# A change to a kernel

A Trainium2 kernel in raw Bass for eight cores. Each change is traced through the code before it is run; then its result is given, and at the end why.

## The inputs

From the reference program:

~~~python
kernel_name = 'mk_prb_d1_jaxref_1024_2c8306'
def setup_inputs(seed: int = 0):
    np.random.seed(seed)
    _w = jnp.asarray
    def _L0_attn_setup():
        import jax, jax.numpy as jnp
        import numpy as np
        B, T, E = (2, 2048, 1024)
        H, DH = (16, 64)
        DKV = 256
        DR = 32
        def _rope(x):
            d = x.shape[-1]
            t = x.shape[-2]
            half = d // 2
            inv = 1.0 / 10000.0 ** (jnp.arange(half, dtype=jnp.float32) / half)
            ang = jnp.arange(t, dtype=jnp.float32)[:, None] * inv[None, :]
            cos, sin = (jnp.cos(ang), jnp.sin(ang))
            x1, x2 = (x[..., :half], x[..., half:])
            return jnp.concatenate([x1 * cos - x2 * sin, x2 * cos + x1 * sin], axis=-1)
        key = jax.random.key(seed)
        ks = jax.random.split(key, 9)
        s = 0.02
        return {'x': jax.random.normal(ks[0], (B, T, E), dtype=jnp.float32), 'Wq': jax.random.normal(ks[1], (E, H * DH), dtype=jnp.float32) * s, 'Wqr': jax.random.normal(ks[2], (E, H * DR), dtype=jnp.float32) * s, 'Wkr': jax.random.normal(ks[3], (E, DR), dtype=jnp.float32) * s, 'Wkvd': jax.random.normal(ks[4], (E, DKV), dtype=jnp.float32) * s, 'Wku': jax.random.normal(ks[5], (DKV, H * DH), dtype=jnp.float32) * s, 'Wvu': jax.random.normal(ks[6], (DKV, H * DH), dtype=jnp.float32) * s, 'Wo': jax.random.normal(ks[7], (E, E), dtype=jnp.float32) * s, 'lobo_log': jnp.zeros((H,), dtype=jnp.float32)}
    _L0_attn_in = _L0_attn_setup()
    def _L0_ffn_setup():
        import jax, jax.numpy as jnp
        import numpy as np
        MANT_BITS = 8
        _PWL_X = jnp.linspace(-4.0, 4.0, 33, dtype=jnp.float32)
        _PWL_Y = 0.5 * _PWL_X * (1.0 + jax.lax.erf(_PWL_X / jnp.sqrt(jnp.float32(2.0))))
        def float2fix(x, mantissa_bits):
            s = jnp.float32(2.0 ** mantissa_bits)
            q = jnp.round(x * s) / s
            return x + jax.lax.stop_gradient(q - x)
        def pwlin_gelu_basic(x, mantissa_bits_in, mantissa_bits_out):
            xq = float2fix(x, mantissa_bits_in)
            y = jnp.interp(xq, _PWL_X, _PWL_Y)
            y = jnp.where(xq > 4.0, xq, jnp.where(xq < -4.0, jnp.float32(0.0), y))
            return float2fix(y, mantissa_bits_out)
        key = jax.random.key(seed)
        k_x, k_w1, k_b1, k_w2, k_b2 = jax.random.split(key, 5)
        dim, ff_dim = (1024, 4096)
        B, S = (32, 512)
        sc1 = 1.0 / np.sqrt(dim)
        sc2 = 1.0 / np.sqrt(ff_dim)
        return {'x': jax.random.normal(k_x, (B, S, dim), dtype=jnp.float32), 'w1': jax.random.uniform(k_w1, (dim, ff_dim), jnp.float32, -sc1, sc1), 'b1': jax.random.uniform(k_b1, (ff_dim,), jnp.float32, -sc1, sc1), 'w2': jax.random.uniform(k_w2, (ff_dim, dim), jnp.float32, -sc2, sc2), 'b2': jax.random.uniform(k_b2, (dim,), jnp.float32, -sc2, sc2)}
    _L0_ffn_in = _L0_ffn_setup()
    _d = {
        "L0_attn_x": _L0_attn_in["x"],
        "L0_attn_Wq": _L0_attn_in["Wq"],
        "L0_attn_Wqr": _L0_attn_in["Wqr"],
        "L0_attn_Wkr": _L0_attn_in["Wkr"],
        "L0_attn_Wkvd": _L0_attn_in["Wkvd"],
        "L0_attn_Wku": _L0_attn_in["Wku"],
        "L0_attn_Wvu": _L0_attn_in["Wvu"],
        "L0_attn_Wo": _L0_attn_in["Wo"],
        "L0_attn_lobo_log": _L0_attn_in["lobo_log"],
        "L0_ffn_w1": _L0_ffn_in["w1"],
        "L0_ffn_b1": _L0_ffn_in["b1"],
        "L0_ffn_w2": _L0_ffn_in["w2"],
        "L0_ffn_b2": _L0_ffn_in["b2"],
    }
    _x0 = _d["L0_attn_x"]
    _d["L0_attn_x"] = jax.random.normal(jax.random.fold_in(jax.random.key(seed), 1), (4, 4096, 1024), dtype=_x0.dtype)
    del _x0
    return _d
~~~

## The kernel

This version passes the check below. Parts that the changes do not touch are left out, as marked.

~~~python
import numpy as np
import ml_dtypes
from contextlib import ExitStack
import concourse.bass as bass
import concourse.mybir as mybir
from concourse.bass_utils import run_bass_kernel_spmd
F32 = mybir.dt.float32
BF16 = mybir.dt.bfloat16
AF = mybir.ActivationFunctionType
ALU = mybir.AluOpType
AX = mybir.AxisListType
B, T, E = 4, 4096, 1024
H = 16
FF = 4096
SCALE96 = float(np.float32(1.0) / np.sqrt(np.float32(96.0), dtype=np.float32))
NEG_BIG = -1.0e20
LN_EPS = 1e-5
ROUND = 49152.0
SEG = 3145728.0
def host_tables(half):
    tiles = [2 * i + half for i in range(16)]
    order = [t for i in range(16) for t in (2 * i + half, 2 * i + 1 - half)]
# ... lines 23 to 29 left out
    cq = np.ascontiguousarray(np.tile(cos[tok_q].T, (8, 1)))
    sq = np.ascontiguousarray(np.tile(sin[tok_q].T, (8, 1)))
    ck, sk = cos[tok_k].T, sin[tok_k].T
    csk = np.ascontiguousarray(np.concatenate([ck, ck, -sk, sk], axis=0))
    q, k = np.arange(128)[:, None], np.arange(128)[None, :]
    tri = np.stack([np.where(q >= k, 0.0, NEG_BIG), np.where(k >= q, 0.0, NEG_BIG)], 1)
    tri = np.ascontiguousarray(tri.reshape(128, 256).astype(np.float32))
    i, kt = np.arange(16)[:, None], np.arange(T)[None, :] // 128
    far = np.where((kt == 2 * i + 1) & (half == 0), NEG_BIG, 0.0).astype(np.float32)
    return tiles, order, tok_q, cq, sq, csk, tri, far
def projection_orders():
    def slab(s):
        return [("lat", s, 0), ("lat", s, 1), ("kr", s, 0)]
    def block(b):
        return [("q", b, oc) for oc in range(8)] + [(k, b, g) for g in range(2) for k in ("qa", "qb")]
    slabs = [q for s in range(8) for q in slab(s)]
    blocks = [q for b in range(4) for q in block(b)]
    weights = (["kvd"] * 3 + [("wq", i) for i in range(4) for _ in range(2)]
               + ["wqr"] * 4 + [("cs", 0)] * 2 + ["rest"] * 5)
    pe, act, dve = [], [], []
    free = {"dma": 1.5, "pe": 0.0, "act": 8.0, "dve": 0.0}
    loaded = turn = done_slab = done_block = 0
    x, w, stats, std, scale, at, end, read = {}, {}, {}, {}, {}, {}, {}, {}
    def known(*times):
        return None if None in times else max(times)
    def place(step):
        return at.get(step)
    while len(pe) < 104 or len(read) < len(pe):
        options = []
        def offer(engine, ready, order, *what):
            if ready is not None:
                options.append((max(free[engine], ready + 0.08), order, engine, what))
        t = len(x)
        if t < 32:
            offer("dma", 0.0 if t < 5 else scale.get(t - 5), 1, "x", t)
        if loaded < len(weights):
            name = weights[loaded]
            hold = {"kvd": 0.0, "wqr": 0.0, "rest": read.get(("kr", 3, 0))}.get(name, 0.0)
            if name[0] == "wq":
                hold = scale.get(9 + name[1])
# ... lines 70 to 79 left out
        bank = len(pe)
        banked = 0.0
        if bank >= 8:
            banked = read.get(pe[bank - 8])
        t = sum(q[0] == "tr" for q in pe)
        if t < 32:
            freed = end.get(("kr", t // 4 - 3, 0)) if t >= 12 else 0.0
            offer("pe", known(scale.get(t), banked, freed), 0, "tr", t)
        if done_slab < 24:
            q = slabs[done_slab]
            offer("pe", known(banked, w.get("kvd"), *(read.get(("tr", i)) for i in
                                                      range(4 * q[1], 4 * q[1] + 4))), 1, "step", q)
        if done_block < 48:
            q = blocks[done_block]
            own = read.get(("tr", 8 * q[1] + 6))
            piece = w.get(("wq", q[2] // 2) if q[0] == "q" else "wqr")
            offer("pe", known(banked, own, piece), 2, "step", q)
        for n, q in enumerate(pe):
            if q in read:
                continue
            if q[0] in ("tr", "lat", "q"):
                ready = end[q]
                if q[0] == "tr" and q[1] % 2 == 1 and q[1] >= 12:
                    ready = known(ready, end.get(("kr", q[1] // 4 - 3, 0)))
                offer("act", ready, 1, "read", q)
# ... lines 105 to 110 left out
        now, _, engine, what = min(options, key=lambda o: o[:2])
# ... lines 112 to 152 left out
def width(qb, kt):
    return 512 - 128 * max(0, kt // 2 - 4 * qb)
# ... lines 155 to 157 left out
        for qb in range(4):
# ... lines 159 to 162 left out
                for kt in tiles:
                    cut.append((kt, at, width(qb, kt)))
                    at += width(qb, kt)
                out.append((h, qb, tuple(cut), tiles is block[-1]))
    return out
def score_stream(units):
    out = [("value", 0, i) for i in range(8)]
    for U, (h, qb, tiles, last) in enumerate(units):
        if U == 0 or units[U - 1][0] != h:
            first = U
            todo = [(("key", "value")[h % 2], h // 2 + 1, i) for i in range(8)] if h < H - 2 else []
        if todo and U - first >= 4 * todo[0][2] + 16 * (todo[0][2] > 3):
            out.append(todo.pop(0))
        out.append(("st", U))
    return out
def ring_items():
    def maxima(h):
        out = []
        for oi in range(16):
            for place in range((oi + 4) // 4):
                w = min(1024, 256 * (oi + 1) - 1024 * place)
                out.append(("max", h, oi, 1024 * place, w, place,
                            oi % 8 == 7 and w + 1024 * place == 256 * (oi + 1)))
        at = next(i for i, q in enumerate(out) if q[6])
        out.insert(at + 3, ("tr", h, 0))
        return out
    items = [("key", 0, i) for i in range(4)] + maxima(0)
    for h in range(H):
        own = maxima(h + 1) if h + 1 < H else []
        own.insert(2, ("tr", h, 1))
        items += own
    return items
def attention_order(units, stream, items):
    last_of = {h: max(i for i, u in enumerate(units) if u[0] == h) for h in range(H)}
    st, ex, pv, yf, rp, rd, m3, mrow, copied, gone = {}, {}, {}, {}, {}, {}, {}, {}, {}, {}
    pe, act, dve, sp = [], [], [], []
    t_pe = t_act = t_dve = t_sp = 0.0
    waiting_act, waiting_dve = [], []
    def cols(U):
        return sum(w for _, _, w in units[U][2])
# ... lines 203 to 214 left out
    def advance_sp():
        nonlocal t_sp
        while len(sp) < len(sp_plan):
            q = sp_plan[len(sp)]
            if q[0] == "m":
# ... lines 220 to 222 left out
                mrow[q[1:]] = t_sp + 2.8
                t_sp += 1.5
            elif q[0] == "k":
                if ("key",) + q[1:] not in copied:
                    return
                t_sp = max(t_sp, copied[("key",) + q[1:]]) + 1.2
                copied["keys", q[1], q[2]] = t_sp + 3.0
            elif q[0] == "y":
                if 4 * q[1] - 1 not in yf:
                    return
                t_sp = max(t_sp, yf[4 * q[1] - 1]) + 1.0
            else:
                if q[1] >= 3:
                    if last_of[q[1] - 3] not in st:
                        return
                    t_sp = max(t_sp, st[last_of[q[1] - 3]])
                t_sp += 1.8
                qh[q[1]] = t_sp + 2.0
            sp.append(q)
    def advance_act():
        nonlocal t_act
        while waiting_act:
            what, i = waiting_act[0]
            if what == "st" and stream[i][0] == "st":
                U = stream[i][1]
# ... lines 248 to 266 left out
            act.append((what, i))
            waiting_act.pop(0)
    def advance_dve():
        nonlocal t_dve
        while waiting_dve:
            what, i = waiting_dve[0]
            if what == "pv":
                t_dve = max(t_dve, pv[i] + 0.1) + 0.95
                yf[4 * units[i][0] + units[i][1]] = t_dve
            elif items[i][0] == "max":
                t_dve = max(t_dve, rp[items[i]] + 0.1) + 0.16 + 1.05e-3 * items[i][4] + 0.35 * items[i][6]
                rd[i] = t_dve
            else:
                _, h, half = items[i]
                if h >= 1 and (h - 1, half) not in mrow:
                    return
                t_dve = max(t_dve, rp[items[i]] + 0.1, mrow.get((h - 1, half), 0)) + 1.35
                rd[i] = m3[h, half] = t_dve
            dve.append((what, i))
            waiting_dve.pop(0)
    def ready_st(n):
        kind, U = stream[n][:2]
        need = [gone.get(n - 3) if n >= 3 else 0.0]
        if kind == "st":
            h, qb, tiles, _ = units[U]
            if tiles[0][0] == 0 and qb % 2 == 0:
                need.append(mrow.get((h, qb // 2)))
        elif U >= 2:
            need.append((st if kind == "key" else pv).get(last_of[2 * U - 3]))
        return None if None in need else max(need)
    def ready_ring(n):
        need = [rd.get(n - 2) if n >= 2 else 0.0]
        q = items[n]
        if q[0] == "max" and q[2] == 0:
            need += [qh.get(q[1]), copied.get(("keys", q[1] // 2, 7))]
        elif q[0] == "tr":
            if q[1] >= 1:
                need.append(mrow.get((q[1] - 1, q[2])))
            need.append(rd.get(max(i for i in range(n) if items[i][0] == "max" and items[i][6]
                                   and items[i][1:3] == (q[1], 8 * q[2] + 7))))
        return None if None in need else max(need)
    def ready_pv(v):
        h, qb, tiles, _ = units[v]
        need = [ex.get(v)]
        if tiles[0][0] == 0:
            if h or qb:
                need.append(yf.get(4 * h + qb - 1))
            need.append(copied.get(("value", h // 2, 7)))
        return None if None in need else max(need)
    nst = nring = npv = scored = 0
    while npv < len(units) or nring < len(items):
        for _ in range(4):
            advance_sp()
            advance_act()
            advance_dve()
        options = []
        if nring < len(items):
            options.append((ready_ring(nring), 0, "ring", nring))
        if nst < len(stream):
            options.append((ready_st(nst), 1, "st", nst))
        if npv < scored:
            options.append((ready_pv(npv), 2, "pv", npv))
        options = [(max(o[0] + 0.08, t_pe),) + o[1:] for o in options if o[0] is not None]
        start, _, what, i = min(options)
        t_pe = start
        if what == "st" and stream[i][0] == "st":
            U = stream[i][1]
            own = sum(kt % 2 == 0 and kt // 2 >= 4 * units[U][1] for kt, _, _ in units[U][2])
            t_pe += cols(U) / 2350 + 0.06 * own + 0.02
            st[U] = t_pe + 0.16
            waiting_act.append(("st", i))
            scored = U + 1
            nst += 1
        elif what == "st":
            t_pe += 0.48
            rp[stream[i]] = t_pe + 0.16
            waiting_act.append(("st", i))
            nst += 1
        elif what == "pv":
            t_pe += cols(i) / 128 * 0.031 + 0.02
            pv[i] = t_pe + 0.16
            if units[i][3]:
                waiting_dve.append(("pv", i))
            npv += 1
        else:
# ... lines 352 to 355 left out
            rp[q] = t_pe + 0.16
            (waiting_act if q[0] == "key" else waiting_dve).append(("ring", i))
            nring += 1
        pe.append((what, i))
    for _ in range(4):
# ... lines 361 to 364 left out
def ring_counts(items):
    seen, out = {}, []
    for q in items:
        seen[q[0]] = seen.get(q[0], 0) + 1
        out.append(seen[q[0]])
    return out
def build_program(nc):
    def din(name, shape):
        return nc.dram_tensor(name, shape, F32, kind="ExternalInput").ap()
# ... lines 374 to 381 left out
    outd = nc.dram_tensor("out", [E, 2048], F32, kind="ExternalOutput").ap()
    w1bf = nc.dram_tensor("w1bf", [FF, E], BF16, kind="Internal").ap()
    w2bf = nc.dram_tensor("w2bf", [FF, E], BF16, kind="Internal").ap()
    wobf = nc.dram_tensor("wobf", [E, E], BF16, kind="Internal").ap()
    rsd = nc.dram_tensor("rsd", [T, 512], F32, kind="Internal").ap()
    keep = ExitStack()
    def sem(name):
        return keep.enter_context(nc.semaphore(name))
    s_bar, s_cst, s_wat = sem("bar"), sem("cst"), sem("wat")
    s_xin = [sem(f"xin{i}") for i in range(5)]
    s_tabq = [sem(f"tabq{i}") for i in range(2)]
    s_tabk = [sem(f"tabk{i}") for i in range(3)]
    s_ln, s_vh, s_pmm, s_pa, s_pd = sem("ln"), sem("vh"), sem("pmm"), sem("pa"), sem("pd")
    s_var, s_std, s_wqrt, s_wkt = sem("var"), sem("std"), sem("wqrt"), sem("wkt")
    s_wqt = [sem(f"wqt{i}") for i in range(4)]
    s_ini, s_qh, s_mrow = sem("ini"), [sem("qh0"), sem("qh1")], sem("mrow")
    s_st, s_ex, s_pv, s_yf = sem("st"), sem("ex"), sem("pv"), sem("yf")
    s_rp, s_mx, s_kev, s_mxf, s_m3 = (sem("rp"), sem("mx"), sem("kev"), sem("mxf"),
                                      sem("m3"))
    s_kv, s_kd = sem("kvproj"), sem("kdma")
    s_ytr, s_wf, s_row, s_vr = sem("ytr"), sem("wf"), sem("row"), sem("vr")
    s_ka, s_c = sem("ka"), sem("ctab")
    s_w1 = [sem(f"w1l{i}") for i in range(6)]
    s_w2 = [sem(f"w2l{i}") for i in range(6)]
    s_wo, s_xt, s_rl = sem("wol"), [sem("xt0"), sem("xt1")], [sem("rl0"), sem("rl1")]
    s_rs, s_os = [sem("rs0"), sem("rs1")], [sem("os0"), sem("os1")]
    s_hmm, s_f, s_g, s_hq = sem("hmm"), sem("fev"), sem("gel"), sem("hq")
    s_rnd, s_seg, s_v3, s_v4, s_v5, s_v6 = (sem("rnd"), sem("seg"), sem("v3"), sem("v4"),
                                            sem("v5"), sem("v6"))
    s_out, s_oev, s_oa, s_b1 = sem("outm"), sem("oev"), sem("oa"), sem("b1")
    def sb(stack, name, shape, dt):
        return stack.enter_context(nc.sbuf_tensor(name, shape, dt))
    XNQ = sb(keep, "xnTq", [128, 8, 2048], BF16)
    QC = sb(keep, "qc", [128, 8, 2048], BF16)
# ... lines 416 to 421 left out
    PS = keep.enter_context(nc.psum_tensor("ps", [128, 4096], F32))
    with ExitStack() as pa:
        latent = sb(pa, "latent", [128, 2, T], BF16)
        QR = sb(pa, "qr", [128, 2, 2, 2048], BF16)
        KR = sb(pa, "kr", [128, T], BF16)
        wku = sb(pa, "wku_sb", [128, 2, E], BF16)
        wvu = sb(pa, "wvu_sb", [128, 2, E], BF16)
        with ExitStack() as p:
            xtile = sb(p, "xtile", [128, 5, E], F32)
            xnt = sb(p, "xnt", [128, 5, E], BF16)
            st = sb(p, "bnst", [128, 2, 2, 6], F32)
            mv = sb(p, "bnmv", [128, 5, 4], F32)
            SLAB = sb(p, "slab", [128, 3, 8, 256], BF16)
            WKVD = sb(p, "wkvd_sb", [128, 8, 256], BF16)
            WKR = sb(p, "wkr_sb", [128, 8, 64], BF16)
            WQ = sb(p, "wq_sb", [128, 8, 1024], BF16)
            WQR = sb(p, "wqr_sb", [128, 8, 512], BF16)
            CQ, SQ = sb(p, "cq_sb", [128, 2, 512], F32), sb(p, "sq_sb", [128, 2, 512], F32)
            CSK = sb(p, "csk_sb", [64, 3, 512], F32)
            RT = sb(p, "ropetmp", [128, 4, 512], F32)
        with ExitStack() as a:
            KA = sb(a, "ka", [128, 4, T], BF16)
            VA = sb(a, "va", [128, 2, 32, 130], BF16)
            QH = sb(a, "qh", [128, 3, 2048], BF16)
            ET = sb(a, "et", [128, 7, 512], BF16)
            KS = sb(a, "kstage", [128, 2048], BF16)
            YT = sb(a, "ytok", [128, 2, 16, 128], BF16)
            MX = sb(a, "mx", [128, 16, 4], F32)
            MF = sb(a, "mf", [128, 2, 8], F32)
            M3 = sb(a, "m3", [8, 2, 3, 128], BF16)
            MR = sb(a, "mr", [8, 128], F32)
            RY = sb(a, "ry", [128, 2, 4, 2], F32)
            W1C = sb(a, "w1c", [128, 6, 8, 128], BF16)
    with ExitStack() as f:
        HQ0 = sb(f, "hq0", [128, 32, 512], BF16)
        WO = sb(f, "wo_sb", [128, 8, 1024], BF16)
        W2C = sb(f, "w2c", [128, 6, 8, 128], BF16)
        T1 = sb(f, "t1", [128, 3, 1024], F32)
        T2 = sb(f, "t2", [128, 2, 1024], F32)
        G0 = sb(f, "g0", [128, 2, 1024], F32)
        G1 = sb(f, "g1", [128, 2, 1024], F32)
        XT = sb(f, "xts", [128, 2, 512], F32)
        RL = sb(f, "rl", [128, 2, 512], F32)
        OT = sb(f, "ot", [128, 512], F32)
        OS = sb(f, "os", [128, 2, 512], F32)
    HQ = [HQ0[:], QC[:].rearrange("p a b -> p (a b)").rearrange("p (c t) -> p c t", t=512)]
    PSTEPS, ACT_FIRST, DVE_FIRST = projection_orders()
    BY_ACT = [i for what, i in ACT_FIRST if what == "read"]
    BY_DVE = [i for what, i in DVE_FIRST if what == "read"]
    def step(*q):
        return PSTEPS.index(q) + 1
    def read_by_act(*q):
        return BY_ACT.index(PSTEPS.index(q)) + 1
    def read_by_dve(*q):
        return BY_DVE.index(PSTEPS.index(("qa",) + q[1:] if q[0] == "qb" else q)) + 1
    UNITS = score_units()
    RING = ring_items()
    STREAM = score_stream(UNITS)
    PE_ORDER, ACT_ORDER, DVE_ORDER, _ = attention_order(UNITS, STREAM, RING)
    COUNT = ring_counts(RING)
    COPIED = [(RING if what == "ring" else STREAM)[i] for what, i in ACT_ORDER
              if what == "ring" or STREAM[i][0] != "st"]
    PASSED = [q for q in STREAM if q[0] != "st"]
    def pbank(n):
        return PS[:, (n % 8) * 512:(n % 8) * 512 + 512]
    YB = PS[:, 0:260].rearrange("p (t c) -> p t c", c=65)
    def passage(n):
        return PS[:, 512 + (n % 3) * 512:1024 + (n % 3) * 512]
    def weights(U):
        return ET[:, U % 7, :]
    def slot(n):
        return PS[:, 2048 + (n % 2) * 1024:3072 + (n % 2) * 1024]
    def last_unit(h):
        return sum(q[0] <= h for q in UNITS)
    def stage_end(e, stage):
        e.sem_inc(s_bar, 1)
        e.wait_ge(s_bar, 5 * stage)
    def copied(kind, pair, part):
        return COPIED.index((kind, pair, part)) + 1
    def sp_program(e):
        def load_x(t):
            e.dma_start(out=xtile[:, t % 5, :], in_=xbd[t * 128:(t + 1) * 128, :]
                        ).then_inc(s_xin[t % 5], 16)
        for t in range(32):
            if t >= 5:
                e.wait_ge(s_ln, t - 4)
            load_x(t)
        for i in range(5):
            e.wait_ge(s_xin[i], 16 * len(range(i, 32, 5)))
        stage_end(e, 1)
        def load_q(h):
            d = QH[:, h % 3, :]
            r = (h % 8) * 16
            e.dma_start(out=d[0:64, :], in_=QC[(h % 2) * 64:(h % 2) * 64 + 64, h // 2, :]
                        ).then_inc(s_qh[h % 2], 16)
            for part in range(2):
                e.dma_start(out=d[64 + 16 * part:80 + 16 * part, :],
                            in_=QR[r:r + 16, part, h // 8, :]).then_inc(s_qh[h % 2], 16)
        def load_max(h, half):
            e.wait_ge(s_m3, 2 * h + half + 1)
            for i in range(3):
                e.dma_start(
                    out=QH[112 + i:113 + i, h % 3, half * 1024:half * 1024 + 1024
                           ].rearrange("p (t c) -> p t c", c=128),
                    in_=M3[:, half, i, :]).then_inc(s_mrow, 16)
        def load_keys(pair, half):
            e.wait_ge(s_kev, copied("key", pair, 4 * half + 3))
            if pair >= 2:
                e.wait_ge(s_st, last_unit(2 * pair - 3))
            c = slice(half * 2048, half * 2048 + 2048)
            for hh in range(2):
                e.dma_start(out=KA[0:64, (2 * pair + hh) % 4, c],
                            in_=KS[64 * hh:64 * hh + 64, :]).then_inc(s_kd, 16)
        load_q(0)
        load_q(1)
        load_max(0, 0)
        for h in range(H):
# ... lines 539 to 548 left out
            if h % 2 == 0 and h >= 2:
                pair = h // 2 - 1
                e.wait_ge(s_yf, 4 * h)
                e.dma_start(out=QC[:, pair, :].rearrange("p (k c) -> p k c", c=128),
                            in_=YT[:, pair % 2, :, :], transpose=True).then_inc(s_ytr, 16)
        e.wait_ge(s_yf, 4 * H)
        e.dma_start(out=QC[:, 7, :].rearrange("p (k c) -> p k c", c=128),
                    in_=YT[:, 1, :, :], transpose=True).then_inc(s_ytr, 16)
        e.wait_ge(s_ytr, 128)
        for i in range(2):
            e.wait_ge(s_qh[i], 384)
        e.wait_ge(s_mrow, 1536)
        e.wait_ge(s_kd, 448)
        def load_w1(tg, fc):
            n = tg * 32 + fc
            if n >= 6:
                e.wait_ge(s_hmm, n - 5)
            e.dma_start(out=W1C[:, n % 6, :, :].rearrange("p a b -> p (a b)"),
                        in_=w1bf[fc * 128:(fc + 1) * 128, :]).then_inc(s_w1[n % 6], 16)
        def load_w2(tg, j):
            n = tg * 32 + j
            if n >= 6:
                e.wait_ge(s_oa, n - 5)
            e.dma_start(out=W2C[:, n % 6, :, :].rearrange("p a b -> p (a b)"),
                        in_=w2bf[j * 128:(j + 1) * 128, :]).then_inc(s_w2[n % 6], 16)
# ... lines 574 to 587 left out
    def pool_program(e):
        def load_w(dst, src, n, landed):
            e.dma_start(out=dst[:, 0:n, :], in_=src.rearrange("(k p) c -> p k c", p=128)
                        ).then_inc(landed, 16)
        def load_csk(s):
            if s >= 3:
                e.wait_ge(s_pd, read_by_dve("kr", s - 3, 0))
            e.dma_start(out=CSK[:, s % 3, :], in_=cskd[:, s * 512:(s + 1) * 512]
                        ).then_inc(s_tabk[s % 3], 16)
        def load_cs(b):
            if b >= 2:
                e.wait_ge(s_pd, read_by_dve("qa", b - 2, 1))
            for dst, src in ((CQ, cqd), (SQ, sqd)):
                e.dma_start(out=dst[:, b % 2, :], in_=src[:, b * 512:(b + 1) * 512]
                            ).then_inc(s_tabq[b % 2], 16)
# ... lines 603 to 638 left out
        for i in range(3):
            e.wait_ge(s_tabk[i], 16 * len(range(i, 8, 3)))
        for i in range(2):
            e.wait_ge(s_tabq[i], 64)
# ... lines 643 to 645 left out
        for hh in range(2):
            e.memset(VA[:, :, :, 65 * hh + 64:65 * hh + 65], 1.0).then_inc(s_ini, 1)
        casts = [(w1bf, w1d, i) for i in range(8)] + [(w2bf, w2d, i) for i in range(8)] \
            + [(wobf, wod, i) for i in range(2)]
# ... lines 650 to 656 left out
        def load_xt(n):
            blk, ft = n // 8, n % 8
            e.dma_start(out=XT[:, n % 2, :], in_=xtd[ft * 128:(ft + 1) * 128,
                                                     blk * 512:(blk + 1) * 512]
                        ).then_inc(s_xt[n % 2], 16)
        def load_rs(n):
            e.dma_start(out=RL[:, n % 2, :], in_=rsd[n * 128:(n + 1) * 128, :]
                        ).then_inc(s_rl[n % 2], 16)
# ... lines 665 to 685 left out
    def pe_program(e):
        for n, q in enumerate(PSTEPS):
# ... lines 688 to 700 left out
            if kind == "lat" and part == 0:
                e.wait_ge(s_pa, max(read_by_act("tr", t) for t in range(4 * s, 4 * s + 4)))
            if kind == "q" and part == 0:
                e.wait_ge(s_pa, max(read_by_act("tr", t) for t in range(8 * s, 8 * s + 8, 2)))
            bank = pbank(n)
            if kind == "tr":
# ... lines 707 to 722 left out
            else:
                for dc in range(8):
                    if kind == "q":
                        wt = WQ[:, dc, part * 128:(part + 1) * 128]
                    else:
                        c = (part if kind == "qa" else 2 + part) * 128
                        wt = WQR[:, dc, c:c + 128]
                    ins = e.matmul(bank, wt, XNQ[:, dc, s * 512:(s + 1) * 512],
                                   start=(dc == 0), stop=(dc == 7))
            ins.then_inc(s_pmm, 1)
        e.wait_ge(s_pmm, len(PSTEPS))
        stage_end(e, 1)
        def ring(n):
            bank = slot(n)
            if n >= 2:
                e.wait_ge({"max": s_mx, "tr": s_m3}.get(RING[n - 2][0], s_kev), COUNT[n - 2])
            if RING[n][0] == "max":
                _, hd, oi, at, w, _, _ = RING[n]
                if oi == 0 and at == 0 and hd < 3:
                    e.wait_ge(s_ka, min(hd + 1, 4) if hd < 2 else 4)
                    e.wait_ge(s_row, 48)
                if oi == 0:
                    e.wait_ge(s_qh[hd % 2], 48 * (hd // 2 + 1))
                    if hd < 2:
                        e.wait_ge(s_kev, copied("key", 0, 3))
                    else:
                        e.wait_ge(s_kd, 64 * (hd // 2))
                last = at + w == 256 * (oi + 1)
                for m in range(0, w, 512):
                    wd = min(512, w - m)
                    masked = last and m + wd == w
                    ins = e.matmul(bank[:, m:m + wd],
                                   QH[0:112, hd % 3, oi * 128:(oi + 1) * 128],
                                   KA[0:112, hd % 4, at + m:at + m + wd],
                                   start=True, stop=not masked)
                    if masked:
                        ins = e.matmul(bank[:, m + wd - 256:m + wd - 128], idb[:], tri[:, 0, :],
                                       start=False, stop=True)
                ins.then_inc(s_rp, 1)
            elif RING[n][0] == "tr":
                _, hd, half = RING[n]
                e.wait_ge(s_mxf, COUNT[n])
                e.transpose(bank[0:8, 0:128], MF[:, half, :], idn[:]).then_inc(s_rp, 1)
            else:
                project_keys(bank, 0, RING[n][2] * 1024, 1024).then_inc(s_rp, 1)
        def project_keys(bank, pair, first, keys):
            for m in range(0, keys, 512):
                for lc in range(2):
                    ins = e.matmul(bank[:, m:m + 512], wku[:, lc, pair * 128:(pair + 1) * 128],
                                   latent[:, lc, first + m:first + m + 512],
                                   start=(lc == 0), stop=(lc == 1))
            return ins
        def project_values(bank, pair, part):
            for k in range(4):
                kc = 4 * part + k
                for lc in range(2):
                    ins = e.matmul(bank[:, k * 128:(k + 1) * 128],
                                   latent[:, lc, kc * 128:(kc + 1) * 128],
                                   wvu[:, lc, pair * 128:(pair + 1) * 128],
                                   start=(lc == 0), stop=(lc == 1))
            return ins
        def weighted(U):
            h, qb, tiles, last = UNITS[U]
            e.wait_ge(s_ex, U + 1)
            if tiles[0][0] == 0:
                if qb == 0:
                    e.wait_ge(s_kev, copied("value", h // 2, 7))
                    if h == 0:
                        e.wait_ge(s_ini, 2)
                if 4 * h + qb >= 1:
                    e.wait_ge(s_yf, 4 * h + qb)
            for kt, at, w in tiles:
                t0 = 4 - w // 128
                for t in range(t0, 4):
                    c = at + (t - t0) * 128
                    ins = e.matmul(YB[:, t, :], weights(U)[:, c:c + 128],
# ... lines 799 to 801 left out
                                   skip_group_check=True)
            ins.then_inc(s_pv, 1)
        def stream(n):
            bank = passage(n)
            if n >= 3:
                if STREAM[n - 3][0] == "st":
                    e.wait_ge(s_ex, STREAM[n - 3][1] + 1)
                else:
                    e.wait_ge(s_kev, copied(*STREAM[n - 3]))
            if STREAM[n][0] == "key":
                _, pair, part = STREAM[n]
                project_keys(bank, pair, 512 * part, 512).then_inc(s_kv, 1)
            elif STREAM[n][0] == "value":
                _, pair, part = STREAM[n]
                project_values(bank, pair, part).then_inc(s_kv, 1)
            else:
                scores_of(STREAM[n][1], bank)
        def scores_of(U, bank):
            h, qb, tiles, _ = UNITS[U]
            if tiles[0][0] == 0 and qb % 2 == 0:
                e.wait_ge(s_mrow, 48 * (2 * h + qb // 2 + 1))
            for kt, at, w in tiles:
                q0 = 512 * qb + 512 - w
                own = kt % 2 == 0 and kt // 2 >= 4 * qb
                ins = e.matmul(bank[:, at:at + w], KA[0:115, h % 4, kt * 128:(kt + 1) * 128],
                               QH[0:115, h % 3, q0:q0 + w], start=True, stop=not own)
                if own:
                    ins = e.matmul(bank[:, at:at + 128], idb[:], tri[:, 1, :],
                                   start=False, stop=True)
            ins.then_inc(s_st, 1)
        for what, i in PE_ORDER:
            if what == "st":
# ... lines 834 to 836 left out
            else:
                ring(i)
        e.wait_ge(s_pv, len(UNITS))
        stage_end(e, 2)
        def out_bank(n):
            return PS[:, 2048 + (n % 4) * 512:2048 + (n % 4) * 512 + 512]
        def hidden(tg, fc):
            n = tg * 32 + fc
            if n >= 4:
                e.wait_ge(s_f, n - 3)
            e.wait_ge(s_w1[n % 6], 16 * (n // 6 + 1))
            for dc in range(8):
                ins = e.matmul(PS[:, (n % 4) * 512:(n % 4) * 512 + 512], W1C[:, n % 6, dc, :],
                               XNQ[:, dc, tg * 512:(tg + 1) * 512],
                               start=(dc == 0), stop=(dc == 7))
            ins.then_inc(s_hmm, 1)
        def heads_out(n):
            blk, ft = n // 8, n % 8
            if n >= 4:
                e.wait_ge(s_oev, n - 3)
            if n == 0:
                e.wait_ge(s_wo, 128)
            for d in range(8):
                ins = e.matmul(out_bank(n), WO[:, d, ft * 128:(ft + 1) * 128],
                               QC[:, d, blk * 512:(blk + 1) * 512],
                               start=(d == 0), stop=(d == 7))
            ins.then_inc(s_out, 1)
        def second(tg, j):
            ft, g = j // 4, j % 4
# ... lines 866 to 872 left out
            for k in range(8):
                ins = e.matmul(out_bank(n), W2C[:, m % 6, k, :], HQ[tg % 2][:, 8 * g + k, :],
                               start=(g == 0 and k == 0), stop=(g == 3 and k == 7))
            ins.then_inc(s_oa, 1)
        for n in range(164):
            if n < 128:
# ... lines 879 to 883 left out
    def act_program(e):
        def std(t):
            e.wait_ge(s_var, t + 1)
            e.activation(mv[:, t % 5, 2:3], mv[:, t % 5, 1:2], AF.Sqrt, bias=gb[:, 2:3]
                         ).then_inc(s_std, 1)
        def read(n):
            q = PSTEPS[n]
            e.wait_ge(s_pmm, n + 1)
# ... lines 892 to 908 left out
        for what, i in ACT_FIRST:
            if what == "std":
                std(i)
            else:
                read(i)
        e.wait_ge(s_pa, len(BY_ACT))
        stage_end(e, 1)
        e.wait_ge(s_cst, 80)
        e.activation(c_tile[:], c_tile[:], AF.Exp).then_inc(s_c, 1)
        def ring(n):
            _, pair, part = RING[n]
            e.wait_ge(s_rp, n + 1)
            for hh in range(2):
                ins = e.activation(KA[0:64, hh, part * 1024:(part + 1) * 1024],
                                   slot(n)[64 * hh:64 * hh + 64, :], AF.Copy)
            ins.then_inc(s_kev, 1)
        def stream(n):
            bank = passage(n)
            if STREAM[n][0] == "st":
                U = STREAM[n][1]
# ... lines 929 to 935 left out
                return
            kind, pair, part = STREAM[n]
            e.wait_ge(s_kv, PASSED.index(STREAM[n]) + 1)
            if kind == "key":
                if part > 3 or pair >= 2:
                    e.wait_ge(s_kd, 64 * (pair - 1) + 32 * (part > 3))
                into = KS[:, 512 * (part % 4):512 * (part % 4) + 512]
                bank = bank[:, :]
            else:
                if pair >= 2:
                    e.wait_ge(s_pv, last_unit(2 * pair - 3))
                into = VA[:, pair % 2, 4 * part:4 * part + 4, :].rearrange(
                    "p k (h c) -> p k h c", c=65)[:, :, :, 0:64]
                bank = bank.rearrange("p (k h c) -> p k h c", k=4, h=2)
            e.activation(into, bank, AF.Copy).then_inc(s_kev, 1)
        for what, i in ACT_ORDER:
            if what == "st":
                stream(i)
            else:
                ring(i)
        e.wait_ge(s_ex, len(UNITS))
        stage_end(e, 2)
        def evacuate(k):
            tg, fp = k // 16, k % 16
            if k == 0:
                e.wait_ge(s_b1, 1)
            if k >= 3:
                e.wait_ge(s_v5, k - 2)
            for i in range(2):
                n = tg * 32 + 2 * fp + i
                e.wait_ge(s_hmm, n + 1)
                e.activation(T1[:, k % 3, 512 * i:512 * i + 512],
                             PS[:, (n % 4) * 512:(n % 4) * 512 + 512], AF.Identity,
                             bias=b1t[:, 2 * fp + i:2 * fp + i + 1]).then_inc(s_f, 1)
        def rounded(k):
            e.wait_ge(s_f, 2 * k + 2)
            e.activation(T1[:, k % 3, :], T1[:, k % 3, :], AF.Identity, bias=gb[:, 3:4]
                         ).then_inc(s_rnd, 1)
        def segment(k):
            e.wait_ge(s_rnd, k + 1)
            if k >= 2:
                e.wait_ge(s_g, 2 * k - 2)
                e.wait_ge(s_v3, k - 1)
            e.activation(T2[:, k % 2, :], T1[:, k % 3, :], AF.Identity, bias=gb[:, 4:5]
                         ).then_inc(s_seg, 1)
        def gelu(k, i):
            e.wait_ge(s_seg, k + 1)
            if k >= 2:
                e.wait_ge(s_hq, k - 1)
            g = (G0, G1)[i]
            e.activation(g[:, k % 2, :], T2[:, k % 2, :], AF.Gelu, bias=gb[:, i:i + 1]
                         ).then_inc(s_g, 1)
# ... lines 988 to 998 left out
    def dve_program(e):
        done = 0
        def after(ins):
            nonlocal done
            done += 1
            ins.then_inc(s_vh, 1)
            e.wait_ge(s_vh, done)
        def ln_stats(t):
            b = t % 2
            x = xtile[:, t % 5, :]
            e.wait_ge(s_xin[t % 5], 16 * (t // 5 + 1))
            if t >= 2:
                e.wait_ge(s_var, t - 1)
            e.bn_stats(st[:, b, 0, :], x[:, 0:512])
            after(e.bn_stats(st[:, b, 1, :], x[:, 512:1024]))
            if t >= 5:
                e.wait_ge(s_ln, t - 4)
            e.bn_aggr(mv[:, t % 5, 0:2], st[:, b, :, :]).then_inc(s_var, 1)
        def ln_scale(t):
            e.wait_ge(s_std, t + 1)
            after(e.reciprocal(mv[:, t % 5, 3:4], mv[:, t % 5, 2:3]))
            if t >= 5:
                e.wait_ge(s_pmm, step("tr", t - 5))
            e.tensor_scalar(xnt[:, t % 5, :], xtile[:, t % 5, :], mv[:, t % 5, 0:1],
                            mv[:, t % 5, 3:4], ALU.subtract, ALU.mult).then_inc(s_ln, 1)
        def rope_k(n, s):
            bank = pbank(n)
            e.wait_ge(s_pmm, n + 1)
            if BY_DVE.index(n) >= 1:
                e.wait_ge(s_pd, BY_DVE.index(n))
            e.wait_ge(s_tabk[s % 3], 16 * (s // 3 + 1))
            e.tensor_tensor(RT[0:32, 0, :], bank[0:32, :], CSK[0:32, s % 3, :], ALU.mult)
            after(e.tensor_tensor(RT[0:32, 1, :], bank[32:64, :], CSK[32:64, s % 3, :],
                                  ALU.mult))
            e.tensor_tensor(KR[64:96, s * 512:(s + 1) * 512], RT[0:32, 0, :],
                            RT[0:32, 1, :], ALU.add).then_inc(s_pd, 1)
        def rope_q(n, b, g):
# ... lines 1036 to 1038 left out
            e.wait_ge(s_pmm, m + 1)
            e.wait_ge(s_pd, BY_DVE.index(n))
            e.wait_ge(s_tabq[b % 2], 32 * (b // 2 + 1))
            e.tensor_tensor(RT[:, 0, :], lo, c, ALU.mult)
# ... lines 1043 to 1054 left out
        for what, i in DVE_FIRST:
# ... lines 1056 to 1061 left out
            else:
                rope_q(i, PSTEPS[i][1], PSTEPS[i][2])
        e.wait_ge(s_pd, len(BY_DVE))
        stage_end(e, 1)
        e.memset(MX[:], -3.0e38)
        for j in range(2):
            e.tensor_copy(KA[64:128, j, :], KR[64:128, :]).then_inc(s_ka, 1)
        def ring(n):
            if RING[n][0] == "max":
                _, hd, oi, _, w, at, last = RING[n]
                if hd == 1 and oi == 0:
                    for j in range(2, 4):
                        e.tensor_copy(KA[64:128, j, :], KR[64:128, :]).then_inc(s_ka, 1)
                e.wait_ge(s_rp, n + 1)
                e.reduce_max(MX[:, oi, at:at + 1], slot(n)[:, 0:w], axis=AX.X).then_inc(s_mx, 1)
                if last:
                    half = oi // 8
                    e.wait_ge(s_mx, COUNT[n])
                    if hd >= 1:
                        e.wait_ge(s_m3, 2 * hd + half - 1)
                    e.reduce_max(MF[:, half, :], MX[:, 8 * half:8 * half + 8, :], axis=AX.X
                                 ).then_inc(s_mxf, 1)
            elif RING[n][0] == "tr":
                split_max(n)
        def split_max(n):
            _, hd, half = RING[n]
            m, d = slot(n)[0:8, 0:128], M3[:, half, :, :]
            e.wait_ge(s_rp, n + 1)
            if hd >= 1:
                e.wait_ge(s_mrow, 48 * (2 * hd + half - 1))
            after(e.tensor_scalar(d[:, 0, :], m, -1.0, None, ALU.mult))
            after(e.scalar_tensor_tensor(MR[:], m, -1.0, d[:, 0, :], ALU.mult, ALU.subtract))
            after(e.tensor_copy(d[:, 1, :], MR[:]))
            e.tensor_tensor(d[:, 2, :], MR[:], d[:, 1, :], ALU.subtract).then_inc(s_m3, 1)
        def normalise(U):
            h, qb, _, _ = UNITS[U]
            n = 4 * h + qb
            r = RY[:, n % 2, :, :]
            e.wait_ge(s_pv, U + 1)
            if n >= 2:
                e.wait_ge(s_yf, n - 1)
            if h >= 4 and h % 2 == 0 and qb == 0:
                e.wait_ge(s_ytr, 16 * (h // 2 - 1))
            if n == 0:
                e.wait_ge(s_c, 1)
            after(e.tensor_scalar(r[:, :, 0:1], YB[:, :, 64:65], c_tile[:, h:h + 1], None,
                                  ALU.add))
            after(e.reciprocal(r[:, :, 1:2], r[:, :, 0:1]))
            c = 64 * (h % 2)
            e.tensor_tensor(YT[:, (h // 2) % 2, 4 * qb:4 * qb + 4, c:c + 64],
                            YB[:, :, 0:64], r[:, :, 1:2].broadcast_to((128, 4, 64)),
                            ALU.mult).then_inc(s_yf, 1)
# ... lines 1114 to 1122 left out
        def offset(k):
            e.wait_ge(s_seg, k + 1)
            a = T1[:, k % 3, :]
            e.scalar_tensor_tensor(a, T2[:, k % 2, :], ROUND - SEG, a, ALU.add, ALU.subtract
                                   ).then_inc(s_v3, 1)
# ... lines 1128 to 1147 left out
        def residual(n):
            e.wait_ge(s_out, n + 1)
            e.wait_ge(s_xt[n % 2], 16 * (n // 2 + 1))
            if n >= 2:
                e.wait_ge(s_rs[n % 2], 16 * (n // 2))
            bank = PS[:, 2048 + (n % 4) * 512:2048 + (n % 4) * 512 + 512]
            e.tensor_tensor(OS[:, n % 2, :], bank, XT[:, n % 2, :], ALU.add).then_inc(s_oev, 1)
# ... lines 1155 to 1184 left out
        for part in range(4):
# ... lines 1186 to 1194 left out
def kernel(L0_attn_x, L0_attn_Wq, L0_attn_Wqr, L0_attn_Wkr, L0_attn_Wkvd,
           L0_attn_Wku, L0_attn_Wvu, L0_attn_Wo, L0_attn_lobo_log,
           L0_ffn_w1, L0_ffn_b1, L0_ffn_w2, L0_ffn_b2):
    def f32(a):
        return np.ascontiguousarray(np.asarray(a, dtype=np.float32))
# ... lines 1200 to 1205 left out
    base = {
# ... lines 1207 to 1215 left out
        "lobo_bc": f32(np.tile(np.asarray(L0_attn_lobo_log, np.float32)[None, :], (128, 1))),
# ... lines 1217 to 1223 left out
    for core in range(8):
        b, half = core // 2, core % 2
# ... lines 1226 to 1234 left out
    for core in range(8):
        b, half = core // 2, core % 2
# ... lines 1237 to 1239 left out
~~~

## The check

Each version is built for the chip and then run in the instruction-level simulator with its race detector on. The run must end, and the outputs must be finite and agree with the reference within bounds. A version can fail by a data race, a semaphore race, a deadlock, NaN or inf, wrong values, a read of memory that it has not written, or a refusal by the build. The simulator fills memory that was never written with NaN and refuses most reads of bytes that still belong to an earlier tile. The race detector takes semaphore waits and drains, with what follows from them, as order. Queue order serves between TensorE's matmuls and transposes, except in the row-tile case below; on another engine it does not order a compute instruction's write after an earlier compute instruction's read, whatever the distance. It also counts as data races, when nothing orders them, two engines on one PSUM bank and 32-partition quadrant, reads included; two matmuls from different row tiles of one tiling mode into one bank and quadrant; and two Pool instructions in which different Q7 cores both read or both write the same 16 partitions, the cores being counted from each operand's start partition. A wait on an engine's compute instruction covers its earlier compute instructions. Most reads of SBUF or PSUM bytes last written under another tensor's name are refused, padding included.

## Change 1, to the kernel above

~~~diff
--- before.py
+++ after.py
@@ -37,11 +37,12 @@
     i, kt = np.arange(16)[:, None], np.arange(T)[None, :] // 128
     far = np.where((kt == 2 * i + 1) & (half == 0), NEG_BIG, 0.0).astype(np.float32)
     return tiles, order, tok_q, cq, sq, csk, tri, far
+LATE = (1, 2, 3)
 def projection_orders():
     def slab(s):
         return [("lat", s, 0), ("lat", s, 1), ("kr", s, 0)]
     def block(b):
-        return [("q", b, oc) for oc in range(8)] + [(k, b, g) for g in range(2) for k in ("qa", "qb")]
+        return [("q", b, oc) for oc in range(1 if b in LATE else 8)] + [(k, b, g) for g in range(2) for k in ("qa", "qb")]
     slabs = [q for s in range(8) for q in slab(s)]
     blocks = [q for b in range(4) for q in block(b)]
     weights = (["kvd"] * 3 + [("wq", i) for i in range(4) for _ in range(2)]
@@ -54,7 +55,7 @@
         return None if None in times else max(times)
     def place(step):
         return at.get(step)
-    while len(pe) < 104 or len(read) < len(pe):
+    while len(pe) < 56 + len(blocks) or len(read) < len(pe):
         options = []
         def offer(engine, ready, order, *what):
             if ready is not None:
@@ -89,7 +90,7 @@
             q = slabs[done_slab]
             offer("pe", known(banked, w.get("kvd"), *(read.get(("tr", i)) for i in
                                                       range(4 * q[1], 4 * q[1] + 4))), 1, "step", q)
-        if done_block < 48:
+        if done_block < len(blocks):
             q = blocks[done_block]
             own = read.get(("tr", 8 * q[1] + 6))
             piece = w.get(("wq", q[2] // 2) if q[0] == "q" else "wqr")
@@ -166,13 +167,17 @@
                 out.append((h, qb, tuple(cut), tiles is block[-1]))
     return out
 def score_stream(units):
-    out = [("value", 0, i) for i in range(8)]
+    late = [("query", pair, b) for pair in range(1, 8) for b in LATE]
+    out = late[:9] + [("value", 0, i) for i in range(8)]
+    late = late[9:]
     for U, (h, qb, tiles, last) in enumerate(units):
         if U == 0 or units[U - 1][0] != h:
             first = U
             todo = [(("key", "value")[h % 2], h // 2 + 1, i) for i in range(8)] if h < H - 2 else []
         if todo and U - first >= 4 * todo[0][2] + 16 * (todo[0][2] > 3):
             out.append(todo.pop(0))
+        if late and U % 3 == 2:
+            out.append(late.pop(0))
         out.append(("st", U))
     return out
 def ring_items():
@@ -232,6 +237,10 @@
                     return
                 t_sp = max(t_sp, yf[4 * q[1] - 1]) + 1.0
             else:
+                if q[1] >= 2:
+                    if ("query", q[1] // 2, LATE[-1]) not in copied:
+                        return
+                    t_sp = max(t_sp, copied["query", q[1] // 2, LATE[-1]])
                 if q[1] >= 3:
                     if last_of[q[1] - 3] not in st:
                         return
@@ -291,7 +300,7 @@
             h, qb, tiles, _ = units[U]
             if tiles[0][0] == 0 and qb % 2 == 0:
                 need.append(mrow.get((h, qb // 2)))
-        elif U >= 2:
+        elif U >= 2 and kind != "query":
             need.append((st if kind == "key" else pv).get(last_of[2 * U - 3]))
         return None if None in need else max(need)
     def ready_ring(n):
@@ -338,7 +347,7 @@
             scored = U + 1
             nst += 1
         elif what == "st":
-            t_pe += 0.48
+            t_pe += 1.8 if stream[i][0] == "query" else 0.48
             rp[stream[i]] = t_pe + 0.16
             waiting_act.append(("st", i))
             nst += 1
@@ -394,7 +403,8 @@
     s_ln, s_vh, s_pmm, s_pa, s_pd = sem("ln"), sem("vh"), sem("pmm"), sem("pa"), sem("pd")
     s_var, s_std, s_wqrt, s_wkt = sem("var"), sem("std"), sem("wqrt"), sem("wkt")
     s_wqt = [sem(f"wqt{i}") for i in range(4)]
-    s_ini, s_qh, s_mrow = sem("ini"), [sem("qh0"), sem("qh1")], sem("mrow")
+    s_ini, s_qh = sem("ini"), [sem("qh0"), sem("qh1")]
+    s_mrow = [sem("mrow0"), sem("mrow1")]
     s_st, s_ex, s_pv, s_yf = sem("st"), sem("ex"), sem("pv"), sem("yf")
     s_rp, s_mx, s_kev, s_mxf, s_m3 = (sem("rp"), sem("mx"), sem("kev"), sem("mxf"),
                                       sem("m3"))
@@ -434,23 +444,23 @@
             SLAB = sb(p, "slab", [128, 3, 8, 256], BF16)
             WKVD = sb(p, "wkvd_sb", [128, 8, 256], BF16)
             WKR = sb(p, "wkr_sb", [128, 8, 64], BF16)
-            WQ = sb(p, "wq_sb", [128, 8, 1024], BF16)
             WQR = sb(p, "wqr_sb", [128, 8, 512], BF16)
             CQ, SQ = sb(p, "cq_sb", [128, 2, 512], F32), sb(p, "sq_sb", [128, 2, 512], F32)
             CSK = sb(p, "csk_sb", [64, 3, 512], F32)
             RT = sb(p, "ropetmp", [128, 4, 512], F32)
+            WQ = sb(p, "wq_sb", [128, 8, 1024], BF16)
         with ExitStack() as a:
             KA = sb(a, "ka", [128, 4, T], BF16)
             VA = sb(a, "va", [128, 2, 32, 130], BF16)
             QH = sb(a, "qh", [128, 3, 2048], BF16)
             ET = sb(a, "et", [128, 7, 512], BF16)
             KS = sb(a, "kstage", [128, 2048], BF16)
-            YT = sb(a, "ytok", [128, 2, 16, 128], BF16)
             MX = sb(a, "mx", [128, 16, 4], F32)
             MF = sb(a, "mf", [128, 2, 8], F32)
             M3 = sb(a, "m3", [8, 2, 3, 128], BF16)
             MR = sb(a, "mr", [8, 128], F32)
             RY = sb(a, "ry", [128, 2, 4, 2], F32)
+            YT = sb(a, "ytok", [128, 2, 16, 128], BF16)
             W1C = sb(a, "w1c", [128, 6, 8, 128], BF16)
     with ExitStack() as f:
         HQ0 = sb(f, "hq0", [128, 32, 512], BF16)
@@ -510,6 +520,8 @@
             e.wait_ge(s_xin[i], 16 * len(range(i, 32, 5)))
         stage_end(e, 1)
         def load_q(h):
+            if h >= 2:
+                e.wait_ge(s_kev, copied("query", h // 2, LATE[-1]))
             d = QH[:, h % 3, :]
             r = (h % 8) * 16
             e.dma_start(out=d[0:64, :], in_=QC[(h % 2) * 64:(h % 2) * 64 + 64, h // 2, :]
@@ -523,7 +535,7 @@
                 e.dma_start(
                     out=QH[112 + i:113 + i, h % 3, half * 1024:half * 1024 + 1024
                            ].rearrange("p (t c) -> p t c", c=128),
-                    in_=M3[:, half, i, :]).then_inc(s_mrow, 16)
+                    in_=M3[:, half, i, :]).then_inc(s_mrow[half], 16)
         def load_keys(pair, half):
             e.wait_ge(s_kev, copied("key", pair, 4 * half + 3))
             if pair >= 2:
@@ -557,7 +569,8 @@
         e.wait_ge(s_ytr, 128)
         for i in range(2):
             e.wait_ge(s_qh[i], 384)
-        e.wait_ge(s_mrow, 1536)
+        for i in range(2):
+            e.wait_ge(s_mrow[i], 768)
         e.wait_ge(s_kd, 448)
         def load_w1(tg, fc):
             n = tg * 32 + fc
@@ -735,7 +748,10 @@
         def ring(n):
             bank = slot(n)
             if n >= 2:
-                e.wait_ge({"max": s_mx, "tr": s_m3}.get(RING[n - 2][0], s_kev), COUNT[n - 2])
+                if RING[n - 2][0] == "key":
+                    e.wait_ge(s_kev, copied(*RING[n - 2]))
+                else:
+                    e.wait_ge({"max": s_mx, "tr": s_m3}[RING[n - 2][0]], COUNT[n - 2])
             if RING[n][0] == "max":
                 _, hd, oi, at, w, _, _ = RING[n]
                 if oi == 0 and at == 0 and hd < 3:
@@ -814,12 +830,19 @@
             elif STREAM[n][0] == "value":
                 _, pair, part = STREAM[n]
                 project_values(bank, pair, part).then_inc(s_kv, 1)
+            elif STREAM[n][0] == "query":
+                _, pair, b = STREAM[n]
+                for dc in range(8):
+                    ins = e.matmul(bank, WQ[:, dc, pair * 128:(pair + 1) * 128],
+                                   XNQ[:, dc, b * 512:(b + 1) * 512],
+                                   start=(dc == 0), stop=(dc == 7))
+                ins.then_inc(s_kv, 1)
             else:
                 scores_of(STREAM[n][1], bank)
         def scores_of(U, bank):
             h, qb, tiles, _ = UNITS[U]
             if tiles[0][0] == 0 and qb % 2 == 0:
-                e.wait_ge(s_mrow, 48 * (2 * h + qb // 2 + 1))
+                e.wait_ge(s_mrow[qb // 2], 48 * (h + 1))
             for kt, at, w in tiles:
                 q0 = 512 * qb + 512 - w
                 own = kt % 2 == 0 and kt // 2 >= 4 * qb
@@ -940,7 +963,8 @@
                 if part > 3 or pair >= 2:
                     e.wait_ge(s_kd, 64 * (pair - 1) + 32 * (part > 3))
                 into = KS[:, 512 * (part % 4):512 * (part % 4) + 512]
-                bank = bank[:, :]
+            elif kind == "query":
+                into = QC[:, pair, part * 512:(part + 1) * 512]
             else:
                 if pair >= 2:
                     e.wait_ge(s_pv, last_unit(2 * pair - 3))
@@ -1088,7 +1112,7 @@
             m, d = slot(n)[0:8, 0:128], M3[:, half, :, :]
             e.wait_ge(s_rp, n + 1)
             if hd >= 1:
-                e.wait_ge(s_mrow, 48 * (2 * hd + half - 1))
+                e.wait_ge(s_mrow[half], 48 * hd)
             after(e.tensor_scalar(d[:, 0, :], m, -1.0, None, ALU.mult))
             after(e.scalar_tensor_tensor(MR[:], m, -1.0, d[:, 0, :], ALU.mult, ALU.subtract))
             after(e.tensor_copy(d[:, 1, :], MR[:]))
@@ -1100,6 +1124,8 @@
             e.wait_ge(s_pv, U + 1)
             if n >= 2:
                 e.wait_ge(s_yf, n - 1)
+            if h == 2 and qb == 0:
+                e.wait_ge(s_kv, PASSED.index(("query", 7, LATE[-1])) + 1)
             if h >= 4 and h % 2 == 0 and qb == 0:
                 e.wait_ge(s_ytr, 16 * (h // 2 - 1))
             if n == 0:
~~~

### Trace

1. The diff, hunk by hunk.
- `LATE`, `block`: blocks 1 to 3 keep only oc 0, so 21 query projections leave stage 1.
- `56 + len(blocks)` and `done_block < len(blocks)`: loop bounds.
- `score_stream`: 21 ("query", pair, b) items, nine in front and twelve spread.
- `advance_sp`, `ready_st`, the 1.8 cost: the planner.
- `s_mrow` becomes two semaphores, one per half; five users change.
- `WQ` moves last in stack p; `YT` moves to just before `W1C` in stack a.
- `load_q`: new wait on `s_kev`.
- PE `ring`: the wait after a key item uses `copied`.
- PE `stream`: query matmuls from WQ and XNQ into a passage bank, `s_kv` +1.
- ACT `stream`: a query is copied into QC; `bank = bank[:, :]` goes.
- `normalise`: wait on `s_kv` at h 2, qb 0.

2. Counts. Passing: 32 tr + 24 slab + 48 block steps = 104. Now the blocks are 12 + 3×5 = 27, and 56 + 27 = 83, which is the number of steps that can be offered. `PSTEPS.index(("tr", …))`, `("kr", …)` and `("qa", …)` still resolve. The printed wait `kind == "q" and part == 0` still occurs once per block. Stage 1 writes pair 0 for all blocks and pairs 1 to 7 for block 0; the late items cover pairs 1..7 × blocks 1..3. The 28 × 512-column areas of pairs 1..7 are each written once.

3. Placement of WQ in bytes per partition, relative to the end of wvu. Stack p: xtile 20480, xnt 10240 (30720), st 96, mv 80 (30896), SLAB 12288 (43184), WKVD 4096 (47280), WKR 1024 (48304), WQR 8192 (56496), CQ and SQ 8192 (64688), CSK 6144 (70832), RT 8192 (79024). WQ is 79024..95408, up to some padding of st and mv.
Stack a: KA 32768, VA 16640 (49408), QH 12288 (61696), ET 7168 (68864), KS 4096 (72960), MX 256, MF 64, M3 1536, MR 512, RY 64 (75392). YT is 75392..83584, W1C 83584..95872. Both totals are those of before, being reorderings, so space is no issue. YT starts at 32×2356 relative, so the move (2432 = 32×76 bytes) preserves its 32-byte alignment, which the Trainium skill asks of DMA transposes.

4. What overwrites WQ while it is still read? KA through RY end at 75392, below WQ. YT slot 0 ends at 79488, so it overlaps WQ by 464 bytes: dc 0, columns 0..231. Those are k = 14 (from column 24) and k = 15 of slot 0, written first by `normalise` with h 0, qb 3. There is no wait on `s_kv` at that place. Does this break pair 1, whose columns are 128..255?
Pair 1 queries are stream items 0 to 2. Even the last late item comes at U = 2 + 3×11 = 35. The column widths per head give qb parts of 2560, 6656, 10752 and 14848 columns, so at least 5, 13, 21 and 29 units of up to 512; head 0 has at least 68 and its end is past U 35. `normalise` does `e.wait_ge(s_pv, U + 1)`, and on PE `weighted(U)` follows the scores of U (`scored = U + 1`), which follow every earlier stream item. A PE wait covers PE's earlier instructions, so the reads are over. Padding st and mv only pushes WQ up and shrinks the overlap. Closed.

5. YT slot 1 (79488..83584) is first written at h 2, qb 0, after `e.wait_ge(s_kv, PASSED.index(("query", 7, LATE[-1])) + 1)`. Later writes at qb 1 to 3 follow on DVE through the same wait. Could that wait hang? The query's increment lies on PE ahead of the awaited `s_pv`, so it is already met. W1C lies over the rest of WQ; the first `load_w1` stands after `e.wait_ge(s_yf, 4 * H)`, which follows all of DVE's normalising. Closed.

6. Who writes WQ and XNQ? Pool's DMAs write WQ in stage 1, and block 0 still multiplies all eight column groups there. The lines with the weight waits (688 to 700) are left out. XNQ is written by ACT; its `s_pa` wait precedes `stage_end(e, 1)`, where all five engines meet. XNQ lives in `keep` and no printed line of stage 2 writes it. No other tensor's write reaches WQ before its reads, by steps 4 and 5. Closed.

7. PSUM. Query n uses `passage(n)`, banks 1 to 3, 512 fp32: one bank. YB is bank 0 and the ring is banks 4 to 7. `stream(n)` waits, for n ≥ 3, on `s_ex` or on `s_kev, copied(*STREAM[n - 3])`. Trip n = 3 (query 2, block 1) waits for the copy of query (1, 1). Trip 17, the first score when head 0 starts, waits for value part 5. The stage barrier covers n = 0..2. The eight matmuls have start at dc 0 and stop at dc 7: one accumulation group per bank. Operands are SBUF bf16, K 128, M 128, legal.

8. ACT and counts. `s_kv` rises in PE stream order, as PASSED counts; `s_kev` rises in ACT order, as COPIED counts. Both are single-engine counters. The query branch leaves `bank` as [128, 512] and `into` is `QC[:, pair, part * 512:...]`, [128, 512]: shapes agree. The key branch loses only an identity slice. Does the copy need a scale that the stage 1 copy applies? Lines 892 to 908 are left out; value and key copies are plain, and nothing printed shows a scale.

9. The ring wait. Formerly a key at n - 2 used COUNT on `s_kev`, a count of ring keys only. With nine queries in the stream that number could be met by a query copy. Now `copied(*RING[n - 2])` is the position of ("key", 0, i) among all copies. Stream keys have pair ≥ 1, so the name is unique. Closed.

10. QC reads. `load_q(2)` waits for query (1, 3); blocks 1 and 2 were copied earlier on ACT. `load_q(14)` and `load_q(15)` wait for pair 7. `load_q(0)` and `load_q(1)` read pair 0, written in stage 1. The transposes into `QC[:, pair]` come after `s_yf` 4h, hence after those heads' scores. Closed.

11. `s_mrow[half]`. `load_max(h, half)` adds 48. For head h + 1 it needs `s_m3`, raised by a `split_max` that waited `s_mrow[half]` ≥ 48(h + 1). So no later DMA increments the semaphore before the earlier three have landed. Scores wait 48(h + 1) on the right half: h 0 gives 48, h 15 gives 768, and the final wait is 768. This also removes any mixing of halves. Lines 539 to 548 are left out; all printed uses are converted.

12. Deadlock. `load_q`'s wait is mirrored in `advance_sp`. Pair 1 to 3 queries need only a free passage bank and ACT, not scores, by `kind != "query"`. Pairs 4 to 7 come by U 35, before `load_q(8)` can be needed. Part of `advance_act` is left out; whether it treats a query generically is not visible. The `todo` insertions are independent of the late ones. `s_qh` for head 0 is met before `load_q(2)`, since `load_max(0, 0)` stands between and needs head 0's maxima. Closed on printed lines.

13. Weighing. No fault stands. The riskiest access is `normalise` of head 0, qb 3, writing the end of YT slot 0 over WQ's first columns; `e.wait_ge(s_pv, U + 1)` closes it. What remains is the left-out planner and copy code. The forecast is that the version passes.

Verdict before the run: it passes the check (chance of passing: 83 in 100).

### Result

The version passed the check. It also gave the right result on a Trainium2 chip.

## Why change 1 passed

A near version failed with a data race:

~~~text
PsumBankConflict: PSUM bank conflict (core 0): PE WRITE(ps) and the earlier Activation READ(ps) both use PSUM bank 4, partitions 0-31, and nothing orders them: the earlier instruction is Activation instruction #118 and engine PE is only synchronized with Activation instructions through #117.
Prior Instruction I-19936 : ACT Activation out=[dt.bfloat16@ka_set:[[16384, 64], [1, 1024]]] in=[dt.float32@ps_set+2048:[[4096, 64], [1, 1024]], 0, 1, 0] func=ActivationFunctionType.Copy 
[cut]
~~~

From that version to this one (the hunks that bear on the fault; 20 others are left out):

~~~diff
--- before.py
+++ after.py
@@ -322,7 +331,7 @@
         options = []
         if nring < len(items):
-            options.append((ready_ring(nring), 1, "ring", nring))
+            options.append((ready_ring(nring), 0, "ring", nring))
         if nst < len(stream):
-            options.append((ready_st(nst), 0, "st", nst))
+            options.append((ready_st(nst), 1, "st", nst))
         if npv < scored:
             options.append((ready_pv(npv), 2, "pv", npv))
@@ -736,5 +749,8 @@
             bank = slot(n)
             if n >= 2:
-                e.wait_ge({"max": s_mx, "tr": s_m3}.get(RING[n - 2][0], s_kev), COUNT[n - 2])
+                if RING[n - 2][0] == "key":
+                    e.wait_ge(s_kev, copied(*RING[n - 2]))
+                else:
+                    e.wait_ge({"max": s_mx, "tr": s_m3}[RING[n - 2][0]], COUNT[n - 2])
             if RING[n][0] == "max":
                 _, hd, oi, at, w, _, _ = RING[n]
~~~

The easiest place to break was the reuse of a ring slot. Slot 0 is PSUM banks 4 and 5, and for even n `ring(n)` may write it only after item n - 2 has been read, by ACT for a key item and by DVE for the others. For a key item, ACT's copy raises `s_kev`, which the stream's copies raise too.

The near version waited on `s_kev` for `COUNT[n - 2]`, a count of ring keys alone. It also planned the stream first (`0, "st"`; `1, "ring"`), so value copies could precede the first key copy. The message fits: its read starts at ps+2048, is 1024 wide on 64 partitions, and goes to the start of KA, so it is `("key", 0, 0)`, first head. The PE write is likely `ring(2)`, whose wait for 1 an earlier value copy can meet; PE knew ACT only through #117, and the read is #118.

This version waits `e.wait_ge(s_kev, copied(*RING[n - 2]))`, the place of that very copy among all ACT copies. It holds whatever precedes it, the new query copies included. The kernel before the change had the old wait; what likely protected it was its order, `0, "ring"`, which put keys first on ties; the full order rests partly on left-out lines.

The rule is the check's: two engines on one bank and quadrant, reads included, need order. The PSUM page says the same.

The trace in hindsight. The forecast was right. Step 9 met the place where the near version failed: it found that the old number counted ring keys alone and that another copy could meet it, and closed it with `copied(*RING[n - 2])`. It named query copies; the near run shows that value copies likely sufficed. Step 13 ranked another access as riskiest.

Step 7 is false in "Trip 17, the first score": items 0 to 8 are queries and 9 to 16 values, and at U = 0 the test `U - first >= 0` puts `("key", 1, 0)` at 17. The first score is item 18 and waits for value part 6. The conclusion on banks stands. Step 1 says that five users of `s_mrow` change; the diff changes its definition and four uses, in `load_max`, SP's final wait, `scores_of` and `split_max`.

Steps 6, 8 and 12 leaned on left-out lines; the pass settles their doubts on weight loads, scaling and deadlock for this version, and the chip run gave the right result.

To carry over. When new work raises a semaphore that several kinds of copy share, or the planned order changes, check that each wait counts every increment up to the awaited one, as `copied(...)` does, and not those of one kind only.
